# A change to a kernel

A Trainium2 kernel in raw Bass. Each change is traced through the code before it is run; then its result is given, and at the end why.

## The kernel

This version passes the check below. Parts that the changes do not touch are left out, as marked.

~~~python
from contextlib import ExitStack
import numpy as np
import concourse.bass as bass
from concourse import mybir
F32 = mybir.dt.float32
F32R = mybir.dt.float32r
ALU = mybir.AluOpType
ACT = mybir.ActivationFunctionType
AX = mybir.AxisListType
P = 128
SEQS, T, D = 16, 256, 256
NT = T // P
KC = D // P
HEADS, DH = 8, 64
INNER = HEADS * DH
IC = INNER // P
CTX, CD = 77, 192
LAYERS = 2
ITEMS = LAYERS * SEQS
HID = int(D * 4 * 2 / 3)
FC = -(-HID // P)
TAIL = HID - (FC - 1) * P
TAIL_G = 64
W1C = 2 * (FC - 1) + 1
QKV = 3 * INNER
EPS = 1e-5
# ... lines 27 to 29 left out
MASKED = -1e30
FAR = 3e38
# ... lines 32 to 39 stand in the diff
    base = (half + 0.4 * DH) / (1.4 * DH)
    power = (np.arange(T, dtype=np.float32) - T // 2) / float(WINDOW // 2)
    scale = (base[None, :] ** power[:, None]).astype(np.float32)
    cos, sin = np.cos(freq.astype(np.float32)), np.sin(freq.astype(np.float32))
    q = scale * np.float32(QK_SCALE)
# ... lines 45 to 54 left out
    return np.eye(P, dtype=np.float32)
def at(n, per, k):
    if isinstance(n, int):
        return n * per + k
    i, c = n
    return i * (2 * per) + (c * per + k)
def of_parity(n):
    return 16 * (n // 2 + 1) if isinstance(n, int) else n[0] * 16 + 16 * (n[1] // 2 + 1)
def plus(n, d):
    return n + d if isinstance(n, int) else (n[0], n[1] + d)
def index(n):
    return n if isinstance(n, int) else n[0] * 2 + n[1]
def later(n):
    return not (isinstance(n, int) and n == 0)
def build(nc, x, ctx_in, xwq, xwk, xwv, xwo, xbo, wqkv, qsc, ksc, wo, lng, lnb, w1, b1, w2, b2, rope, mask, ident, out):
    ctx = ExitStack()
    with ctx:
        def sb(name, shape, dt=F32, where=ctx):
            return where.enter_context(nc.sbuf_tensor(name, shape, dt))
        def sem(name):
            return ctx.enter_context(nc.semaphore(name))
        y_dram = nc.dram_tensor("y_state", (SEQS, P, NT, D), F32, kind="Internal").ap()
        x1_dram = nc.dram_tensor("x1_state", (SEQS, P, NT, D), F32, kind="Internal").ap()
        pb = ctx.enter_context(nc.psum_tensor("pb", [P, 8, 512], F32))
        ones_at = sb("ones_at", [P, P])
        id_f = ones_at[:]
        mask_t = sb("mask_t", [P, 2, P])
        half_neg = sb("half_neg", [P, 2 * HEADS])
        eps_t = sb("eps_t", [P, NT])
        cos_t = sb("cos_t", [P, LAYERS, NT, 2, DH])
        sin_t = sb("sin_t", [P, LAYERS, NT, 2, DH])
# ... lines 86 to 89 left out
        wqkv_hi = sb("wqkv_hi", [P, KC, QKV], F32R)
        wqkv_lo = sb("wqkv_lo", [P, KC, QKV], F32R)
        wo_hi = sb("wo_hi", [P, IC, D], F32R)
        wo_lo = sb("wo_lo", [P, IC, D], F32R)
        w1_hi = sb("w1_hi", [P, KC, W1C, P], F32R)
        w1_lo = sb("w1_lo", [P, KC, W1C, P], F32R)
        w2_hi = sb("w2_hi", [P, FC, D], F32R)
# ... lines 97 to 102 stand in the diff
        x_mv = sb("x_mv", [P, 2, NT, 2])
        x_ve = sb("x_ve", [P, 2, NT])
        x_rs = sb("x_rs", [P, 2, NT])
        X = ExitStack()
        rope_raw = sb("rope_raw", [P, 2, NT, 2, DH], where=X)
        bo_t = sb("bo_t", [P, D], where=X)
# ... lines 109 to 124 stand in the diff
        x_nm = sb("x_nm", [P, XUNITS, 4], where=X)
        x_sum = sb("x_sum", [P, XUNITS, 4], where=X)
        x_inv = sb("x_inv", [P, XUNITS, 4], where=X)
        xo_hi = sb("xo_hi", [P, IC, D], F32R, X)
        xo_lo = sb("xo_lo", [P, IC, D], F32R, X)
# ... lines 130 to 135 stand in the diff
        r_sin = sb("r_sin", [P, NT, 2 * INNER], where=L)
        n_sq = sb("n_sq", [P, NT, 2 * HEADS], where=L)
        n_cl = sb("n_cl", [P, NT, 2 * HEADS], where=L)
        n_inv = sb("n_inv", [P, NT, 2 * HEADS], where=L)
        qk_t = sb("qk_t", [P, 2, IC, T], where=L)
# ... lines 141 to 161 left out
        qk_sq = sb("qk_sq", [P, 2 * INNER], where=L)
        x_cur = sb("x_cur", [P, NT, D], where=L)
        x_res = sb("x_res", [P, NT, D], where=L)
        x_orig = sb("x_orig", [P, NT, D], where=L)
        xt_hi = sb("xt_hi", [P, 2 * T + 1], F32R, L)
# ... lines 167 to 183 stand in the diff
        x_ptr, x_ptc, x_av = sem("x_ptr"), sem("x_ptc"), sem("x_av")
        x_ohi, x_olo, x_wo = sem("x_ohi"), sem("x_olo"), sem("x_wo")
        x_res1, y_bst, y_bmv, y_eps, y_rst, y_norm = [sem(n) for n in (
            "x_res1", "y_bst", "y_bmv", "y_eps", "y_rst", "y_norm")]
        x1_store, y_store = sem("x1_store"), sem("y_store")
        tail_w, tail_load = sem("tail_w"), sem("tail_load")
# ... lines 190 to 201 left out
        dve_bst, dve_bmv, pool_eps, pool_rst, dve_h = [sem(n) for n in ("dve_bst", "dve_bmv", "pool_eps", "pool_rst", "dve_h")]
        pe_ht, act_h, dve_hhi, dve_hlo = sem("pe_ht"), sem("act_h"), sem("dve_hhi"), sem("dve_hlo")
        pe_w1, act_gelu, dve_hg, dve_hghi, pool_hglo = [sem(n) for n in ("pe_w1", "act_gelu", "dve_hg", "dve_hghi", "pool_hglo")]
        pe_w2, dve_x2 = sem("pe_w2"), sem("dve_x2")
        CONSTS = 0
        x_rows = x.rearrange("s (t p) d -> s p t d", p=P)
# ... lines 208 to 221 stand in the diff
            b = None if whole and not 1 <= g <= SEQS else plus(g, -1)
            d = None if whole and g < 2 else plus(g, -2)
            return a, b, d, (g if whole else g[1]) % 2
        def l_iterations(eng, run, between):
            for layer in range(LAYERS):
# ... lines 227 to 247 left out
        S_BANK = [3, 4, 3, 4, 3, 4]
        PT_BANK = [5, 7, 5, 7, 5, 2]
        QT_BANK = [5, 4, 1, 2]
# ... lines 251 to 260 left out
        block = ctx.enter_context(nc.Block())
        @block.sync
        def _(sp):
            nonlocal CONSTS
# ... lines 265 to 284 stand in the diff
            ]
            for layer in range(LAYERS):
# ... lines 287 to 296 left out
            CONSTS = 16 * len(consts)
            def load_b(layer):
                sp.dma_start(raw_b[:, 0:IC * D].rearrange("p (c n) -> p c n", c=IC),
                             wo[layer].rearrange("(c p) n -> p c n", p=P)).then_inc(raw_b_in, 16)
                sp.dma_start(raw_b[:, IC * D:(IC + FC) * D].rearrange("p (c n) -> p c n", c=FC),
                             w2[layer].rearrange("(c p) n -> p c n", p=P)).then_inc(raw_b_in, 16)
            def load_qkv(layer):
                sp.dma_start(raw_a[:].rearrange("p (c n) -> p c n", c=KC),
                             wqkv[layer].rearrange("(c p) n -> p c n", p=P)).then_inc(raw_a_in, 16)
# ... lines 306 to 344 stand in the diff
                sp.wait_ge(w_lo, WEIGHT["w20" if layer == 0 else "w21"])
                sp.dma_start(w2_hi[rest, FC - 1].bitcast(F32), w2_lo[rest, FC - 1].bitcast(F32)).then_inc(tail_w, 16)
# ... lines 347 to 359 left out
            def run_l(g, layer=None):
                a, b, c, d, par = l_roles(g)
                if has_next(a):
                    sp.wait_ge(pe_xt, at(a, 1, 1))
                    sp.dma_start(x_cur[:], one(y_dram, seq_of(plus(a, 1), layer))).then_inc(cur_load, 16)
# ... lines 365 to 371 stand in the diff
                    if b is not None:
                        sp.dma_start(x_res[:], one(y_dram, seq_of(b, layer))).then_inc(res_load, 16)
                    if layer_of(c, layer) == LAYERS - 1:
                        if later(plus(c, -SEQS)):
                            sp.wait_ge(pool_x1b, at(plus(c, -1), 1, 1))
                        sp.dma_start(x_orig[:], one(x1_dram, seq_of(c, layer))).then_inc(orig_load, 16)
                if d is not None:
# ... lines 379 to 381 left out
                    dst = out_rows if layer_of(d, layer) == LAYERS - 1 else y_dram
# ... lines 383 to 391 left out
        def _(pe):
            def bank(b):
                return pb[:, b]
            def split_product(dst, pairs):
                for n, (s_hi, s_lo, m_hi, m_lo) in enumerate(pairs):
                    for k, (s, m) in enumerate(((s_hi, m_hi), (s_hi, m_lo), (s_lo, m_hi))):
                        mm = pe.matmul(dst, s, m, start=(n == 0 and k == 0),
                                       stop=(n == len(pairs) - 1 and k == 2))
                return mm
            def turn_x(n):
                pe.wait_ge(cur_load, at(n, 16, 16))
                for c in range(KC):
                    for t in range(NT):
# ... lines 405 to 432 stand in the diff
                pe.wait_ge(x_pn, at(b, XUNITS, u + 1))
                if u >= 2:
                    pe.wait_ge(x_ptc, at(b, XUNITS, u - 1))
                for k in range(4):
                    mm = pe.transpose(pb[0:CTX, u % 2, k * P:k * P + P], x_p[:, u, k, :], id_f)
                mm.then_inc(x_ptr, 1)
            def x_values(b, par, t):
# ... lines 440 to 442 left out
                for k in range(4):
                    for odd in range(2):
                        h = 2 * k + odd
                        r, col = odd * DH, (k % 2) * T + t * P
                        mm = pe.matmul(pb[r:r + DH, 6 + k // 2, col:col + P], x_v[0:CTX, par, h * DH:h * DH + DH],
                                       x_pt[0:CTX, 2 * t + odd, k, :], start=True, stop=True)
                mm.then_inc(x_av, 1)
            def x_out(a, d):
                if isinstance(d, int) and d == 0:
# ... lines 452 to 459 stand in the diff
                                       [(xo_hi_t[:, c, rows], xo_lo_t[:, c, rows], xo_hi[:, c], xo_lo[:, c])
                                        for c in range(IC)])
                mm.then_inc(x_wo, 1)
            def x_queries(a):
                pe.wait_ge(x_thi, at(a, 1, 1))
                pe.wait_ge(x_tlo, at(a, 1, 1))
                for c in range(IC):
                    cols = slice(c * P, c * P + P)
                    mm = split_product(pb[:, 4 + c // 2, (c % 2) * T:(c % 2) * T + T],
                                       [(xq_hi[:, k, cols], xq_lo[:, k, cols], xn_hi[:, k], xn_lo[:, k])
# ... lines 470 to 492 stand in the diff
                if isinstance(g, int) and g == SEQS + 1:
                    turn_x(0)
                if d is not None:
                    x_out(a, d)
                if a is not None:
                    x_queries(a)
                if b is not None:
                    x_scores(b, was, 1)
                    x_probs(b, 0)
# ... lines 502 to 520 stand in the diff
                if (t, part) == (0, 1):
                    pe.wait_ge(act_xhi, at(a, 1, 1))
# ... lines 523 to 535 left out
                cols = slice(part * INNER, part * INNER + INNER)
                mm = split_product(bank(b), [(xt_hi[:, c * T + t * P:c * T + t * P + P],
# ... lines 538 to 540 left out
            def turn_h(b, c):
# ... lines 542 to 544 left out
                for k in range(KC):
                    for t in range(NT):
                        mm = pe.transpose(pb[:, 3, k * T + t * P:k * T + t * P + P], h_n[:, t, k * P:k * P + P], id_f)
# ... lines 548 to 669 left out
            def run_l(g, layer=None):
# ... lines 671 to 732 left out
                    turn_qk(a, b, c, 3)
                if b is not None:
# ... lines 735 to 741 stand in the diff
        @block.scalar
# ... lines 743 to 772 stand in the diff
                    act.wait_ge(x_ptr, at(plus(b, -1), XUNITS, u + 1))
                for k in range(4):
                    e = nc.scalar.activation(x_p[:, u, k, :], pb[:, 2 + u % 2, k * P:k * P + CTX], ACT.Exp,
                                             bias=x_nm[:, u, k:k + 1], scale=1.0, accum_out=x_sum[:, u, k:k + 1])
                e.then_inc(x_exp, 1)
            def x_probs_copy(b, u):
                act.wait_ge(x_ptr, at(b, XUNITS, u + 1))
                nc.scalar.activation(x_pt[0:CTX, u].rearrange("p k n -> p (k n)"), pb[0:CTX, u % 2],
                                     ACT.Copy).then_inc(x_ptc, 1)
            def run_x(g):
# ... lines 783 to 809 stand in the diff
                    x_probs_copy(b, 2)
                    x_probs_copy(b, 3)
                    act.wait_ge(x_av, at(b, NT, NT))
                    for k in range(2):
                        nc.scalar.activation(xo_hi_t[:, 2 * k:2 * k + 2].rearrange("p c t -> p (c t)"), pb[:, 6 + k],
# ... lines 815 to 825 stand in the diff
                nc.scalar.activation(dst, pb[:, 3].rearrange("p (c t) -> p c t", c=KC), ACT.Copy).then_inc(act_xhi, 1)
            def square(a, t, part):
# ... lines 828 to 875 left out
            def copy_qk(a, k):
                act.wait_ge(pe_qkt, at(a, 4, k + 1))
                nc.scalar.activation(qk_t[:, k // 2, 2 * (k % 2):2 * (k % 2) + 2].rearrange("p c t -> p (c t)"),
                                     pb[:, QT_BANK[k]], ACT.Copy).then_inc(act_qkt, 1)
            def next_weights(g, m):
# ... lines 881 to 887 stand in the diff
                                             raw_a[:].rearrange("p (c n) -> p c n", c=KC)[:, :, cols], ACT.Copy)
                    if m == 2:
                        e.then_inc(w_hi, 1)
                if g == SEQS + 1 and m == 0:
                    act.wait_ge(raw_b_in, 64)
# ... lines 893 to 950 left out
            def between(g):
# ... lines 952 to 958 stand in the diff
        @block.vector
        def _(dve):
            def split_lo(name, src, hi, lo):
                dve.wait_ge(w_hi, WEIGHT[name])
                nc.vector.tensor_tensor(lo, src, hi.bitcast(F32), ALU.subtract).then_inc(w_lo, 1)
# ... lines 964 to 988 left out
            def x_turned_lo(a):
                dve.wait_ge(x_thi, at(a, 1, 1))
                nc.vector.tensor_tensor(xn_lo[:].rearrange("p c t -> p (c t)"), pb[:, 0],
                                        xn_hi[:].rearrange("p c t -> p (c t)").bitcast(F32),
                                        ALU.subtract).then_inc(x_tlo, 1)
            def x_maxes(b, u):
                dve.wait_ge(x_s, at(b, XUNITS, u + 1))
                nc.vector.tensor_reduce(x_nm[:, u], pb[:, 2 + u % 2].rearrange("p (k n) -> p k n", k=4)[:, :, 0:CTX],
                                        AX.X, ALU.max, negate=True).then_inc(x_max, 1)
            def x_norm_probs(b, u):
                dve.wait_ge(x_exp, at(b, XUNITS, u + 1))
                nc.vector.reciprocal(x_inv[:, u], x_sum[:, u]).then_inc(x_rec, 1)
# ... lines 1001 to 1016 stand in the diff
                    x_norm_probs(b, 0)
# ... lines 1018 to 1037 left out
                if d is not None:
# ... lines 1039 to 1042 left out
                    for t in range(NT):
                        e = nc.vector.tensor_scalar(y_x[:, t], x1_x[:, t], x_mv[:, 1, t, 0:1], x_rs[:, 1, t:t + 1],
                                                    ALU.subtract, ALU.mult)
                    e.then_inc(y_norm, 1)
                if b is not None:
                    x_norm_probs(b, 2)
                if ahead:
# ... lines 1050 to 1060 stand in the diff
                        hi = xo_hi_t[:, 2 * k:2 * k + 2].rearrange("p c t -> p (c t)")
                        nc.vector.tensor_tensor(xo_lo_t[:, 2 * k:2 * k + 2].rearrange("p c t -> p (c t)"), pb[:, 6 + k],
# ... lines 1063 to 1080 stand in the diff
                if later(c):
                    dve.wait_ge(pool_x1b, at(plus(c, -1), 1, 1))
# ... lines 1083 to 1174 left out
            def run_l(g, layer=None):
# ... lines 1176 to 1252 left out
                if isinstance(g, int) and g == SEQS - 1:
                    split_lo("qkv1", raw_a[:].rearrange("p (c n) -> p c n", c=KC), wqkv_hi[:], wqkv_lo[:])
                if isinstance(g, int) and g == SEQS + 2:
                    split_lo("w21", raw_b[:, IC * D:].rearrange("p (c n) -> p c n", c=FC), w2_hi[:], w2_lo[:])
            def between(g):
# ... lines 1258 to 1272 stand in the diff
                pool.wait_ge(s_eps, at(n, 1, 1))
                nc.gpsimd.tensor_tensor(out, eps_out, half_neg[:, 0:NT], ALU.pow).then_inc(s_out, 1)
            def x_bias_rows(a, par):
                pool.wait_ge(x_load[par], of_parity(a))
                nc.gpsimd.tensor_tensor(x_b[:, par], x_in[:, par], bo_t[:].unsqueeze(1).broadcast_to([P, NT, D]),
                                        ALU.add).then_inc(x_bias, 1)
            def run_x(g):
                a, b, d, par = x_roles(g)
# ... lines 1281 to 1297 stand in the diff
                pool.wait_ge(dve_cl, at(a, NT, t + 1))
                nc.gpsimd.tensor_tensor(n_inv[:, t], n_cl[:, t], half_neg[:], ALU.pow).then_inc(pool_inv, 1)
# ... lines 1300 to 1345 left out
def kernel(x, ctx_768, L0_xattn_Wq, L0_xattn_Wk, L0_xattn_Wv, L0_xattn_Wo, L0_xattn_bo, L0_ffn_wqkv, L0_ffn_q_scale,
# ... lines 1347 to 1349 left out
    def rows_padded(w, rows):
        w = np.asarray(w)
        p = np.zeros(w.shape[:-2] + (rows,) + w.shape[-1:], w.dtype)
        p[..., :w.shape[-2], :] = w
        return p
# ... lines 1355 to 1358 left out
    for m in range(FC):
        n = P if m < FC - 1 else TAIL
        for part in range(2):
            src = slice(part * HID + m * P, part * HID + m * P + n)
            chunk, to = (2 * m + part, 0) if m < FC - 1 else (W1C - 1, part * TAIL_G)
            w1_p[:, :, chunk, to:to + n] = w1[:, :, src]
            b1_p[:, to:to + n, part, m] = b1[:, src]
    w2 = rows_padded(L0_ffn_w2, FC * P)
    tail = w2[:, HID - TAIL:HID]
    w2[:, HID:HID + TAIL] = tail
    w2[:, HID + TAIL + 1:HID + 2 * TAIL + 1] = tail
# ... lines 1370 to 1378 stand in the diff
        "w1": w1_p.reshape(LAYERS, D, W1C * P), "b1": b1_p,
        "w2": w2, "b2": np.asarray(L0_ffn_b2)[0],
# ... lines 1381 to 1391 left out
~~~

## The check

Each version is built for the chip and then run in the instruction-level simulator with its race detector on. The run must end, and the outputs must be finite and agree with the reference within bounds. A version can fail by a data race, a semaphore race, a deadlock, NaN or inf, wrong values, a read of memory that it has not written, or a refusal by the build. The simulator fills memory that was never written with NaN and refuses most reads of bytes that still belong to an earlier tile. The race detector takes semaphore waits and drains, with what follows from them, as order. Queue order serves between TensorE's matmuls and transposes, except in the row-tile case below; on another engine it does not order a compute instruction's write after an earlier compute instruction's read, whatever the distance. It also counts as data races, when nothing orders them, two engines on one PSUM bank and 32-partition quadrant, reads included; two matmuls from different row tiles of one tiling mode into one bank and quadrant; and two Pool instructions in which different Q7 cores both read or both write the same 16 partitions, the cores being counted from each operand's start partition. A wait on an engine's compute instruction covers its earlier compute instructions. Most reads of SBUF or PSUM bytes last written under another tensor's name are refused, padding included.

## Change 1, to the kernel above

~~~diff
--- before.py
+++ after.py
@@ -32,8 +32,11 @@
 UNITS = 6
 XUNITS = 4
 SHIFT_PIECES = [(0, 112), (112, 15)]
+GROUP = 4
+GROUPS = SEQS // GROUP
+GCTX = GROUP * CTX
 WEIGHT = {name: n + 1 for n, name in enumerate(
-    ["xq", "xo", "wo0", "w20", "qkv0", "w10", "qkv1", "wo1", "w11", "w21"])}
+    ["xq", "xk", "xv", "xo", "wo0", "w20", "q0", "k0", "v0", "w10a", "w10b", "w10c", "qkv1", "wo1", "w11", "w21"])}
 def rope_tables():
     half = np.arange(0, DH, 2, dtype=np.float32)
     freq = np.arange(T, dtype=np.float32)[:, None] * (1.0 / 10000.0 ** (half / DH))[None, :]
@@ -97,6 +100,8 @@
         w2_lo = sb("w2_lo", [P, FC, D], F32R)
         raw_a = sb("raw_a", [P, KC * QKV])
         raw_b = sb("raw_b", [P, (IC + FC) * D])
+        xk_raw = raw_a[:, 2 * KC * INNER:3 * KC * INNER].rearrange("p (c n) -> p c n", c=2)
+        xv_raw = raw_b[:, 0:2 * INNER].rearrange("p (c n) -> p c n", c=2)
         x2 = sb("x2", [P, 2, NT, D])
         x1_x, y_x = x2[:, 0], x2[:, 1]
         x_st = sb("x_st", [P, 2, NT, 6])
@@ -109,16 +114,12 @@
         sc_t = sb("sc_t", [P, LAYERS, 2, 2, DH], where=X)
         xq_hi = sb("xq_hi", [P, KC, INNER], F32R, X)
         xq_lo = sb("xq_lo", [P, KC, INNER], F32R, X)
-        xk_w = sb("xk_w", [P, 2, INNER], where=X)
-        xv_w = sb("xv_w", [P, 2, INNER], where=X)
         x_in = sb("x_in", [P, 2, NT, D], where=X)
-        c_in = sb("c_in", [P, 2, D], where=X)
         xn = sb("xn", [P, NT, D], where=X)
         xn_hi = sb("xn_hi", [P, KC, T], F32R, X)
         xn_lo = sb("xn_lo", [P, KC, T], F32R, X)
-        c_t = sb("c_t", [P, 2, CTX], where=X)
         xq_t = sb("xq_t", [P, 2, IC, T], where=X)
-        xk_t = sb("xk_t", [P, 2, IC, CTX], where=X)
+        xk_t = sb("xk_t", [P, 2, IC, GCTX], where=X)
         x_v = sb("x_v", [P, 2, INNER], where=X)
         x_p = sb("x_p", [P, XUNITS, 4, CTX], where=X)
         x_pt = sb("x_pt", [P, XUNITS, 4, P], where=X)
@@ -130,6 +131,13 @@
         xo_hi_t = sb("xo_hi_t", [P, IC, T], F32R, X)
         xo_lo_t = sb("xo_lo_t", [P, IC, T], F32R, X)
         x_b = sb("x_b", [P, 2, NT, D], where=X)
+        xk_hi = sb("xk_hi", [P, 2, INNER], F32R, X)
+        xk_lo = sb("xk_lo", [P, 2, INNER], F32R, X)
+        xv_hi = sb("xv_hi", [P, 2, INNER], F32R, X)
+        xv_lo = sb("xv_lo", [P, 2, INNER], F32R, X)
+        c_hi = sb("c_hi", [P, 2, 2, GCTX], F32R, X)
+        c_lo = sb("c_lo", [P, 2, GCTX], F32R, X)
+        c_raw = sb("c_raw", [P, 2, GCTX], where=X)
         X.close()
         L = ctx.enter_context(ExitStack())
         r_cos = sb("r_cos", [P, NT, 2 * INNER], where=L)
@@ -167,17 +175,19 @@
         xt_lo = sb("xt_lo", [P, 2 * T + 1], F32R, L)
         id_in, const_in = sem("id_in"), sem("const_in")
         raw_a_in, raw_b_in = sem("raw_a_in"), sem("raw_b_in")
+        xq_in, xk_in, xv_in, bo_in = sem("xq_in"), sem("xk_in"), sem("xv_in"), sem("bo_in")
         w_hi, w_lo = sem("w_hi"), sem("w_lo")
         const_made = sem("const_made")
         zero_made = sem("zero_made")
-        x_load, c_load = [sem(f"x_load{u}") for u in range(2)], [sem(f"c_load{u}") for u in range(2)]
+        norm_made = sem("norm_made")
+        x_load, c_load = [sem(f"x_load{u}") for u in range(2)], sem("c_load")
         x_bst, x_bmv = sem("x_bst"), sem("x_bmv")
         x_eps, x_rst = sem("x_eps"), sem("x_rst")
         x_norm = sem("x_norm")
         x_bias = sem("x_bias")
-        x_tr, c_tr = sem("x_tr"), sem("c_tr")
+        x_tr = sem("x_tr")
         x_thi, x_tlo = sem("x_thi"), sem("x_tlo")
-        c_cp = sem("c_cp")
+        c_rounded, c_rest = sem("c_rounded"), sem("c_rest")
         x_pq, x_pk, x_pv = sem("x_pq"), sem("x_pk"), sem("x_pv")
         x_cq, x_ck, x_cv = sem("x_cq"), sem("x_ck"), sem("x_cv")
         x_s, x_max, x_exp, x_rec, x_pn = sem("x_s"), sem("x_max"), sem("x_exp"), sem("x_rec"), sem("x_pn")
@@ -208,14 +218,11 @@
         out_rows = out.rearrange("s (t p) d -> s p t d", p=P)
         def one(t, n):
             return t[bass.ds(n, 1)].rearrange("o p t d -> p (o t) d")
-        def x_iterations(eng, run):
-            for g in range(3):
+        def x_iterations(run):
+            for g in range(SEQS + 2):
                 run(g)
-            with eng.Fori(1, SEQS // 2 - 1) as i:
-                for u in range(2):
-                    run((i, u + 1))
-            for g in range(SEQS - 1, SEQS + 2):
-                run(g)
+        def next_keys(a):
+            return ((a - 1) // GROUP + 1, (a - 1) % GROUP) if a is not None and 1 <= a <= SEQS - GROUP else None
         def x_roles(g):
             whole = isinstance(g, int)
             a = None if whole and g >= SEQS else g
@@ -265,20 +272,24 @@
             def load_x(n):
                 par = (n if isinstance(n, int) else n[1]) % 2
                 sp.dma_start(x_in[:, par], one(x_rows, index(n))).then_inc(x_load[par], 16)
-                sp.dma_start(c_in[0:CTX, par, 0:CD],
-                             ctx_in[bass.ds(index(n), 1)].rearrange("o s d -> s (o d)")).then_inc(c_load[par], 16)
-            sp.wait_ge(zero_made, 1)
+            def load_c(group):
+                if group:
+                    sp.wait_ge(c_rest, group)
+                sp.dma_start(c_raw[:], ctx_in[:, :, group * GCTX:(group + 1) * GCTX].rearrange("c p n -> p c n")).then_inc(c_load, 16)
+            def load_kv(w, to, done):
+                sp.dma_start(to, w.rearrange("(c p) n -> p c n", p=P)).then_inc(done, 16)
             load_x(0)
             sp.dma_start(ones_at[:], ident).then_inc(id_in, 16)
             sp.dma_start(raw_a[:, 0:KC * INNER].rearrange("p (c n) -> p c n", c=KC),
-                         xwq.rearrange("(c p) n -> p c n", p=P)).then_inc(raw_a_in, 16)
+                         xwq.rearrange("(c p) n -> p c n", p=P)).then_inc(xq_in, 16)
+            load_kv(xwk, xk_raw, xk_in)
+            load_c(0)
+            load_kv(xwv, xv_raw, xv_in)
+            load_x(1)
+            sp.dma_start(bo_t[:], xbo.partition_broadcast(P)).then_inc(bo_in, 16)
             sp.dma_start(raw_a[:, KC * INNER:KC * INNER + IC * D].rearrange("p (c n) -> p c n", c=IC),
                          xwo.rearrange("(c p) n -> p c n", p=P)).then_inc(raw_a_in, 16)
-            load_x(1)
             consts = [
-                (xk_w[:], xwk.rearrange("(c p) n -> p c n", p=P)),
-                (xv_w[:], xwv.rearrange("(c p) n -> p c n", p=P)),
-                (bo_t[:], xbo.partition_broadcast(P)),
                 (mask_t[:], mask),
                 (rope_raw[:], rope),
                 (b2_t[:], b2.partition_broadcast(P)),
@@ -306,39 +317,40 @@
             def load_w1(layer):
                 sp.dma_start(raw_a[:, 0:KC * W1C * P].rearrange("p (c n) -> p c n", c=KC),
                              w1[layer].rearrange("(c p) n -> p c n", p=P)).then_inc(raw_a_in, 16)
-            load_b(0)
             def run_x(g):
                 a, b, d, par = x_roles(g)
+                if g == 0:
+                    load_c(1)
+                    sp.wait_ge(w_lo, WEIGHT["xv"])
+                    load_b(0)
+                if g in (GROUP, 2 * GROUP):
+                    load_c(g // GROUP + 1)
                 if d is not None:
-                    sp.wait_ge(x_res1, at(d, 1, 1))
-                    sp.dma_start(one(x1_dram, index(d)), x1_x).then_inc(x1_store, 16)
-                    sp.wait_ge(y_norm, at(d, 1, 1))
-                    sp.dma_start(one(y_dram, index(d)), y_x).then_inc(y_store, 16)
-                if not isinstance(g, int) or g < SEQS - 2:
-                    sp.wait_ge(x_norm, at(a, 1, 1))
-                    sp.wait_ge(x_bias, at(a, 1, 1))
-                    sp.wait_ge(c_tr, at(a, 1, 1))
-                    load_x(plus(a, 2))
-                if isinstance(g, int) and g == 0:
+                    sp.wait_ge(x_res1, d + 1)
+                    sp.dma_start(one(x1_dram, d), x1_x).then_inc(x1_store, 16)
+                    sp.wait_ge(y_norm, d + 1)
+                    sp.dma_start(one(y_dram, d), y_x).then_inc(y_store, 16)
+                if g < SEQS - 2:
+                    sp.wait_ge(x_norm, a + 1)
+                    sp.wait_ge(x_bias, a + 1)
+                    load_x(a + 2)
+                if g == 0:
                     sp.wait_ge(w_lo, WEIGHT["xo"])
                     load_qkv(0)
-                if isinstance(g, int) and g == 1:
-                    sp.wait_ge(w_lo, WEIGHT["qkv0"])
+                if g == 4:
+                    sp.wait_ge(w_lo, WEIGHT["w20"])
+                    load_b(1)
+                if g == 6:
+                    sp.wait_ge(w_lo, WEIGHT["v0"])
                     load_w1(0)
-                    load_b(1)
-                if isinstance(g, int) and g == SEQS - 1:
+                if g == SEQS - 1:
                     sp.wait_ge(y_store, 16 * (SEQS - 2))
+                    sp.wait_ge(x_pv, SEQS)
                     sp.dma_start(x_cur[:], one(y_dram, 0)).then_inc(cur_load, 16)
                     sp.dma_start(x_res[:], one(y_dram, 0)).then_inc(res_load, 16)
-                    sp.wait_ge(w_lo, WEIGHT["w10"])
+                    sp.wait_ge(w_lo, WEIGHT["w10c"])
                     load_qkv(1)
-            for g in range(3):
-                run_x(g)
-            with sp.Fori(1, SEQS // 2 - 2) as i:
-                for u in range(2):
-                    run_x((i, u + 1))
-            for g in range(SEQS - 3, SEQS + 2):
-                run_x(g)
+            x_iterations(run_x)
             second, third = slice(TAIL, 2 * TAIL), slice(2 * TAIL + 1, 3 * TAIL + 1)
             rest = slice(TAIL, 2 * TAIL + 1)
             def tail_weights(layer):
@@ -365,7 +377,7 @@
                 if isinstance(d, int) and d == SEQS:
                     tail_weights(1)
                 if isinstance(g, int) and g == 2:
-                    sp.wait_ge(zero_made, 2)
+                    sp.wait_ge(zero_made, 1)
                 if c is not None:
                     sp.wait_ge(dve_x1, at(c, 1, 1))
                     shift_down(c)
@@ -405,28 +417,24 @@
                         mm = pe.transpose(pb[:, 3, c * T + t * P:c * T + t * P + P], x_cur[:, t, c * P:c * P + P], id_f)
                 mm.then_inc(pe_xt, 1)
             pe.wait_ge(id_in, 16)
-            def x_turn(a, par):
+            def x_turn(a):
                 pe.wait_ge(x_norm, at(a, 1, 1))
                 for c in range(KC):
                     for t in range(NT):
                         mm = pe.transpose(pb[:, 0, c * T + t * P:c * T + t * P + P], xn[:, t, c * P:c * P + P], id_f)
                 mm.then_inc(x_tr, 1)
-                pe.wait_ge(c_load[par], of_parity(a))
-                for c in range(2):
-                    mm = pe.transpose(pb[:, 1, c * P:c * P + CTX], c_in[0:CTX, par, c * P:c * P + P],
-                                      id_f[0:CTX, 0:CTX])
-                mm.then_inc(c_tr, 1)
             def x_scores(b, par, t):
                 if t == 0:
                     pe.wait_ge(x_cq, at(b, 2, 2))
-                    pe.wait_ge(x_ck, at(b, 1, 1))
+                    pe.wait_ge(x_ck, IC * (b // GROUP + 1))
                 else:
                     pe.wait_ge(x_exp, at(b, XUNITS, 2))
                 for k in range(4):
                     for odd in range(2):
                         r = odd * DH
                         mm = pe.matmul(pb[:, 2 + odd, k * P:k * P + CTX], xq_t[r:r + DH, par, k, t * P:t * P + P],
-                                       xk_t[r:r + DH, par, k, :], start=True, stop=True)
+                                       xk_t[r:r + DH, b // GROUP % 2, k, b % GROUP * CTX:(b % GROUP + 1) * CTX],
+                                       start=True, stop=True)
                         if k == 3:
                             mm.then_inc(x_s, 1)
             def x_probs(b, u):
@@ -452,8 +460,6 @@
                     pe.wait_ge(w_lo, WEIGHT["xo"])
                 pe.wait_ge(x_ohi, at(d, 2, 2))
                 pe.wait_ge(x_olo, at(d, 2, 2))
-                if a is not None:
-                    pe.wait_ge(c_cp, at(a, 1, 1))
                 for t in range(NT):
                     rows = slice(t * P, t * P + P)
                     mm = split_product(pb[:, 1, t * D:t * D + D],
@@ -470,23 +476,29 @@
                                         for k in range(KC)])
                     if c % 2:
                         mm.then_inc(x_pq, 1)
-            def x_keys_values(a):
-                if isinstance(a, int) and a == 0:
-                    pe.wait_ge(const_in, CONSTS)
-                pe.wait_ge(c_cp, at(a, 1, 1))
-                for c in range(IC):
-                    for k in range(2):
-                        mm = pe.matmul(pb[:, 6, c * P:c * P + CTX], xk_w[:, k, c * P:c * P + P], c_t[:, k, :],
-                                       start=(k == 0), stop=(k == 1))
-                mm.then_inc(x_pk, 1)
-                for k in range(2):
-                    mm = pe.matmul(pb[0:CTX, 7, :], c_t[:, k, :], xv_w[:, k, :], start=(k == 0), stop=(k == 1))
-                mm.then_inc(x_pv, 1)
+            def over_context(dst, pairs):
+                for k, (s, m) in enumerate(pairs):
+                    mm = pe.matmul(dst, s, m, start=(k == 0), stop=(k == 4))
+                return mm
+            def x_keys(group, c, b):
+                pe.wait_ge(c_rest, group + 1)
+                u, cols = group % 2, slice(c * P, c * P + P)
+                over_context(pb[:, b, 0:GCTX], [(xk_hi[:, 0, cols], c_hi[:, u, 0]), (xk_hi[:, 0, cols], c_lo[:, u]),
+                                                (xk_lo[:, 0, cols], c_hi[:, u, 0]), (xk_hi[:, 1, cols], c_hi[:, u, 1]),
+                                                (xk_lo[0:DH, 1, cols], c_hi[0:DH, u, 1])]).then_inc(x_pk, 1)
+            def x_values_of(a):
+                if a == 0:
+                    pe.wait_ge(w_lo, WEIGHT["xv"])
+                u, cols = a // GROUP % 2, slice(a % GROUP * CTX, (a % GROUP + 1) * CTX)
+                over_context(pb[0:CTX, 7, :], [(c_hi[:, u, 0, cols], xv_hi[:, 0]), (c_hi[:, u, 0, cols], xv_lo[:, 0]),
+                                               (c_lo[:, u, cols], xv_hi[:, 0]), (c_hi[:, u, 1, cols], xv_hi[:, 1]),
+                                               (c_hi[0:DH, u, 1, cols], xv_lo[0:DH, 1])]).then_inc(x_pv, 1)
+            FIRST_KEYS = [2, 3, 1, 6]
             def run_x(g):
                 a, b, d, par = x_roles(g)
                 was = 1 - par
                 if isinstance(g, int) and g == 0:
-                    x_turn(0, 0)
+                    x_turn(0)
                     pe.wait_ge(w_lo, WEIGHT["xq"])
                 if b is not None:
                     x_scores(b, was, 0)
@@ -502,19 +514,26 @@
                     if d is not None:
                         pe.wait_ge(x_res1, at(d, 1, 1))
                     x_probs(b, 1)
-                if a is not None:
-                    x_keys_values(a)
+                if a == 0:
+                    pe.wait_ge(w_lo, WEIGHT["xk"])
+                    for c in range(IC):
+                        x_keys(0, c, FIRST_KEYS[c])
+                if next_keys(a):
+                    x_keys(*next_keys(a), 6)
+                if a is not None:
+                    x_values_of(a)
                 if b is not None:
                     x_probs(b, 2)
                     x_probs(b, 3)
+                    if next_keys(a):
+                        pe.wait_ge(x_ck, IC + a)
                     if a is not None:
-                        pe.wait_ge(x_ck, at(a, 1, 1))
                         pe.wait_ge(x_cv, at(a, 1, 1))
                     for t in range(NT):
                         x_values(b, was, t)
                 if a is not None and not (isinstance(a, int) and a == SEQS - 1):
-                    x_turn(plus(a, 1), 1 - par)
-            x_iterations(pe, run_x)
+                    x_turn(plus(a, 1))
+            x_iterations(run_x)
             QKV_BANK = {(0, 0): 0, (0, 1): 1, (0, 2): 2, (1, 0): 0, (1, 1): 1, (1, 2): 2}
             def project(a, d, t, part):
                 b = QKV_BANK[t, part]
@@ -735,7 +754,8 @@
                     out_product(b, 1)
             def between(g):
                 if g == 0:
-                    pe.wait_ge(w_lo, WEIGHT["w10"])
+                    pe.wait_ge(w_lo, WEIGHT["w10c"])
+                    pe.wait_ge(zero_made, 1)
                 elif g == SEQS:
                     pe.wait_ge(w_lo, WEIGHT["qkv1"])
             l_iterations(pe, run_l, between)
@@ -743,30 +763,32 @@
         def _(act):
             def split_hi(name, src, dst):
                 nc.scalar.activation(dst, src, ACT.Copy).then_inc(w_hi, 1)
-            act.wait_ge(raw_a_in, 32)
-            split_hi("xq", raw_a[:, 0:KC * INNER].rearrange("p (c n) -> p c n", c=KC), xq_hi[:])
-            split_hi("xo", raw_a[:, KC * INNER:KC * INNER + IC * D].rearrange("p (c n) -> p c n", c=IC), xo_hi[:])
-            def split_third(g, m):
-                if not isinstance(g, int) or not 1 <= g <= 2:
-                    return
-                if g == 1:
+            def layer_weights(g):
+                if g == 2:
+                    act.wait_ge(raw_b_in, 32)
+                    split_hi("wo0", raw_b[:, 0:IC * D].rearrange("p (c n) -> p c n", c=IC), wo_hi[:])
+                if g == 3:
+                    split_hi("w20", raw_b[:, IC * D:].rearrange("p (c n) -> p c n", c=FC), w2_hi[:])
+                if 4 <= g < 7:
+                    act.wait_ge(raw_a_in, 32)
+                    cols = slice((g - 4) * INNER, (g - 3) * INNER)
+                    split_hi("qkv"[g - 4] + "0", raw_a[:].rearrange("p (c n) -> p c n", c=KC)[:, :, cols], wqkv_hi[:, :, cols])
+                if 8 <= g < 11:
                     act.wait_ge(raw_a_in, 48)
-                    cols = slice(m * INNER, m * INNER + INNER)
-                    e = nc.scalar.activation(wqkv_hi[:, :, cols], raw_a[:].rearrange("p (c n) -> p c n", c=KC)[:, :, cols],
-                                             ACT.Copy)
-                else:
-                    act.wait_ge(raw_a_in, 64)
-                    chunks = slice(m * 4, min(m * 4 + 4, W1C))
-                    e = nc.scalar.activation(w1_hi[:, :, chunks], raw_a[:, 0:KC * W1C * P].rearrange(
-                        "p (c m n) -> p c m n", c=KC, n=P)[:, :, chunks], ACT.Copy)
-                if m == 2:
-                    e.then_inc(w_hi, 1)
+                    chunks = slice((g - 8) * 4, min((g - 7) * 4, W1C))
+                    split_hi("w10" + "abc"[g - 8], raw_a[:, 0:KC * W1C * P].rearrange(
+                        "p (c m n) -> p c m n", c=KC, n=P)[:, :, chunks], w1_hi[:, :, chunks])
+            def c_round(group):
+                act.wait_ge(c_load, 16 * (group + 1))
+                if group >= 2:
+                    act.wait_ge(x_pv, GROUP * (group - 1))
+                nc.scalar.activation(c_hi[:, group % 2], c_raw[:], ACT.Copy).then_inc(c_rounded, 1)
             def x_turned(a):
                 act.wait_ge(x_tr, at(a, 1, 1))
                 nc.scalar.activation(xn_hi[:].rearrange("p c t -> p (c t)"), pb[:, 0], ACT.Copy).then_inc(x_thi, 1)
-                act.wait_ge(c_tr, at(a, 1, 1))
-                nc.scalar.activation(c_t[:], pb[:, 1, 0:2 * P].rearrange("p (c n) -> p c n", c=2)[:, :, 0:CTX],
-                                     ACT.Copy).then_inc(c_cp, 1)
+            def copy_keys(group, c, b):
+                act.wait_ge(x_pk, IC * group + c + 1)
+                nc.scalar.activation(xk_t[:, group % 2, c], pb[:, b, 0:GCTX], ACT.Copy).then_inc(x_ck, 1)
             def x_exps(b, u):
                 act.wait_ge(x_max, at(b, XUNITS, u + 1))
                 if later(b):
@@ -783,27 +805,33 @@
                 a, b, d, par = x_roles(g)
                 if isinstance(g, int) and g == 0:
                     x_turned(0)
+                    act.wait_ge(xq_in, 16)
+                    split_hi("xq", raw_a[:, 0:KC * INNER].rearrange("p (c n) -> p c n", c=KC), xq_hi[:])
+                    act.wait_ge(xk_in, 16)
+                    split_hi("xk", xk_raw, xk_hi[:])
+                    c_round(0)
+                    act.wait_ge(xv_in, 16)
+                    split_hi("xv", xv_raw, xv_hi[:])
                 if b is not None:
                     x_exps(b, 0)
                     x_exps(b, 1)
-                split_third(g, 0)
                 if a is not None:
                     for k in range(2):
                         act.wait_ge(x_pq, at(a, 2, k + 1))
                         nc.scalar.activation(xq_t[:, par, 2 * k:2 * k + 2].rearrange("p c t -> p (c t)"), pb[:, 4 + k],
                                              ACT.Copy, scale=DH ** -0.5).then_inc(x_cq, 1)
-                split_third(g, 1)
+                layer_weights(g)
                 if b is not None:
                     x_exps(b, 2)
                     x_probs_copy(b, 0)
-                split_third(g, 2)
-                if b is not None:
                     x_exps(b, 3)
                     x_probs_copy(b, 1)
-                if a is not None:
-                    act.wait_ge(x_pk, at(a, 1, 1))
-                    nc.scalar.activation(xk_t[:, par], pb[:, 6].rearrange("p (c n) -> p c n", c=IC)[:, :, 0:CTX],
-                                         ACT.Copy).then_inc(x_ck, 1)
+                if a == 0:
+                    for c in range(IC):
+                        copy_keys(0, c, (2, 3, 1, 6)[c])
+                if next_keys(a):
+                    copy_keys(*next_keys(a), 6)
+                if a is not None:
                     act.wait_ge(x_pv, at(a, 1, 1))
                     nc.scalar.activation(x_v[0:CTX, par], pb[0:CTX, 7], ACT.Copy).then_inc(x_cv, 1)
                 if b is not None:
@@ -815,11 +843,13 @@
                                              ACT.Copy).then_inc(x_ohi, 1)
                 if a is not None and not (isinstance(a, int) and a == SEQS - 1):
                     x_turned(plus(a, 1))
-                if isinstance(g, int) and g == 0:
-                    act.wait_ge(raw_b_in, 32)
-                    split_hi("wo0", raw_b[:, 0:IC * D].rearrange("p (c n) -> p c n", c=IC), wo_hi[:])
-                    split_hi("w20", raw_b[:, IC * D:].rearrange("p (c n) -> p c n", c=FC), w2_hi[:])
-            x_iterations(act, run_x)
+                if g == 0:
+                    act.wait_ge(raw_a_in, 16)
+                    split_hi("xo", raw_a[:, KC * INNER:KC * INNER + IC * D].rearrange("p (c n) -> p c n", c=IC), xo_hi[:])
+                    c_round(1)
+                if g in (GROUP, 2 * GROUP):
+                    c_round(g // GROUP + 1)
+            x_iterations(run_x)
             def x_hi(n):
                 act.wait_ge(pe_xt, at(n, 1, 1))
                 dst = shifted(xt_hi)
@@ -881,7 +911,7 @@
                 if not isinstance(g, int):
                     return
                 if g == SEQS - 1 and m < 3:
-                    act.wait_ge(raw_a_in, 80)
+                    act.wait_ge(raw_a_in, 64)
                     act.wait_ge(pe_qkv, 6 * SEQS)
                     cols = slice(m * INNER, m * INNER + INNER)
                     e = nc.scalar.activation(wqkv_hi[:, :, cols],
@@ -952,7 +982,7 @@
                 if g == 0:
                     x_hi(0)
                 elif g == SEQS + 2:
-                    act.wait_ge(raw_a_in, 96)
+                    act.wait_ge(raw_a_in, 80)
                     act.wait_ge(pe_w1, FC * SEQS)
                     split_hi("w11", raw_a[:, 0:KC * W1C * P].rearrange("p (c m n) -> p c m n", c=KC, n=P), w1_hi[:])
             l_iterations(act, run_l, between)
@@ -1001,16 +1031,45 @@
                 dve.wait_ge(x_rec, at(b, XUNITS, u + 1))
                 nc.vector.tensor_tensor(x_p[:, u], x_p[:, u], x_inv[:, u].unsqueeze(2).broadcast_to([P, 4, CTX]),
                                         ALU.mult).then_inc(x_pn, 1)
+            def layer_weights(g):
+                if g == 2:
+                    split_lo("wo0", raw_b[:, 0:IC * D].rearrange("p (c n) -> p c n", c=IC), wo_hi[:], wo_lo[:])
+                if g == 3:
+                    split_lo("w20", raw_b[:, IC * D:].rearrange("p (c n) -> p c n", c=FC), w2_hi[:], w2_lo[:])
+                if 4 <= g < 7:
+                    cols = slice((g - 4) * INNER, (g - 3) * INNER)
+                    split_lo("qkv"[g - 4] + "0", raw_a[:].rearrange("p (c n) -> p c n", c=KC)[:, :, cols],
+                             wqkv_hi[:, :, cols], wqkv_lo[:, :, cols])
+                if 8 <= g < 11:
+                    chunks = slice((g - 8) * 4, min((g - 7) * 4, W1C))
+                    split_lo("w10" + "abc"[g - 8], raw_a[:, 0:KC * W1C * P].rearrange(
+                        "p (c m n) -> p c m n", c=KC, n=P)[:, :, chunks], w1_hi[:, :, chunks], w1_lo[:, :, chunks])
+                if g == 12:
+                    dve.wait_ge(const_in, CONSTS)
+                    for layer in range(LAYERS):
+                        for j, tab in enumerate((cos_t, sin_t)):
+                            nc.vector.tensor_tensor(
+                                tab[:, layer].rearrange("p t j d -> p t (j d)"),
+                                rope_raw[:, j].rearrange("p t j d -> p t (j d)"),
+                                sc_t[:, layer, j].rearrange("p j d -> p (j d)").unsqueeze(1).broadcast_to([P, NT, 2 * DH]),
+                                ALU.mult).then_inc(const_made, 1)
+            def c_rests(group):
+                u = group % 2
+                dve.wait_ge(c_rounded, group + 1)
+                nc.vector.tensor_tensor(c_lo[:, u], c_raw[:, 0], c_hi[:, u, 0].bitcast(F32), ALU.subtract)
+                nc.vector.tensor_tensor(c_hi[DH:P, u, 1], c_raw[DH:P, 1], c_hi[DH:P, u, 1].bitcast(F32),
+                                        ALU.subtract).then_inc(c_rest, 1)
             def run_x(g):
                 a, b, d, par = x_roles(g)
                 ahead = a is not None and not (isinstance(a, int) and a == SEQS - 1)
-                if isinstance(g, int) and g == 0:
+                if g == 0:
                     x_stats(0, 0)
                     x_normed(0, 0)
+                    x_turned_lo(0)
                     split_lo("xq", raw_a[:, 0:KC * INNER].rearrange("p (c n) -> p c n", c=KC), xq_hi[:], xq_lo[:])
-                    x_turned_lo(0)
-                    split_lo("xo", raw_a[:, KC * INNER:KC * INNER + IC * D].rearrange("p (c n) -> p c n", c=IC), xo_hi[:],
-                             xo_lo[:])
+                    split_lo("xk", xk_raw, xk_hi[:], xk_lo[:])
+                    c_rests(0)
+                    split_lo("xv", xv_raw, xv_hi[:], xv_lo[:])
                 if b is not None:
                     x_maxes(b, 0)
                     x_maxes(b, 1)
@@ -1050,11 +1109,7 @@
                     x_normed(plus(a, 1), 1 - par)
                 if b is not None:
                     x_norm_probs(b, 3)
-                if isinstance(g, int) and g == 1:
-                    split_lo("qkv0", raw_a[:].rearrange("p (c n) -> p c n", c=KC), wqkv_hi[:], wqkv_lo[:])
-                if isinstance(g, int) and g == 2:
-                    split_lo("w10", raw_a[:, 0:KC * W1C * P].rearrange("p (c m n) -> p c (m n)", c=KC, n=P),
-                             w1_hi[:].rearrange("p c m n -> p c (m n)"), w1_lo[:].rearrange("p c m n -> p c (m n)"))
+                layer_weights(g)
                 if b is not None:
                     for k in range(2):
                         dve.wait_ge(x_ohi, at(b, 2, k + 1))
@@ -1063,18 +1118,13 @@
                                                 hi.bitcast(F32), ALU.subtract).then_inc(x_olo, 1)
                 if ahead:
                     x_turned_lo(plus(a, 1))
-                if isinstance(g, int) and g == 0:
-                    dve.wait_ge(const_in, CONSTS)
-                    for layer in range(LAYERS):
-                        for j, tab in enumerate((cos_t, sin_t)):
-                            nc.vector.tensor_tensor(
-                                tab[:, layer].rearrange("p t j d -> p t (j d)"),
-                                rope_raw[:, j].rearrange("p t j d -> p t (j d)"),
-                                sc_t[:, layer, j].rearrange("p j d -> p (j d)").unsqueeze(1).broadcast_to([P, NT, 2 * DH]),
-                                ALU.mult).then_inc(const_made, 1)
-                    split_lo("wo0", raw_b[:, 0:IC * D].rearrange("p (c n) -> p c n", c=IC), wo_hi[:], wo_lo[:])
-                    split_lo("w20", raw_b[:, IC * D:].rearrange("p (c n) -> p c n", c=FC), w2_hi[:], w2_lo[:])
-            x_iterations(dve, run_x)
+                if g == 0:
+                    split_lo("xo", raw_a[:, KC * INNER:KC * INNER + IC * D].rearrange("p (c n) -> p c n", c=IC), xo_hi[:],
+                             xo_lo[:])
+                    c_rests(1)
+                if g in (GROUP, 2 * GROUP):
+                    c_rests(g // GROUP + 1)
+            x_iterations(run_x)
             def residual(c):
                 dve.wait_ge(pe_wo, at(c, 1, 1))
                 dve.wait_ge(res_load, at(c, 16, 16))
@@ -1258,15 +1308,13 @@
                 if g == 0:
                     dve.wait_ge(const_made, 2 * LAYERS)
                 elif g == 2:
-                    dve.wait_ge(zero_made, 2)
+                    dve.wait_ge(zero_made, 1)
             l_iterations(dve, run_l, between)
         @block.gpsimd
         def _(pool):
-            nc.gpsimd.memset(half_neg[:], -0.5)
-            nc.gpsimd.memset(eps_t[:], EPS)
-            nc.gpsimd.memset(xt_hi[:, T:T + 1].bitcast(F32), 0.0)
-            nc.gpsimd.memset(xt_lo[:, T:T + 1].bitcast(F32), 0.0)
-            nc.gpsimd.memset(c_in[:], 0.0).then_inc(zero_made, 1)
+            nc.gpsimd.memset(half_neg[:], -0.5).then_inc(norm_made, 1)
+            nc.gpsimd.memset(eps_t[:], EPS).then_inc(norm_made, 1)
+            pool.wait_ge(norm_made, 2)
             def deviation(var, eps_out, out, n, s_in, s_in_v, s_eps, s_out):
                 pool.wait_ge(s_in, s_in_v)
                 nc.gpsimd.tensor_tensor(eps_out, var, eps_t[:], ALU.add).then_inc(s_eps, 1)
@@ -1281,17 +1329,21 @@
                 ahead = a is not None and not (isinstance(a, int) and a == SEQS - 1)
                 if isinstance(g, int) and g == 0:
                     deviation(x_mv[:, 0, :, 1], x_ve[:, 0], x_rs[:, 0], 0, x_bmv, 1, x_eps, x_rst)
-                    pool.wait_ge(const_in, CONSTS)
-                    x_bias_rows(0, 0)
-                    x_bias_rows(1, 1)
                 if d is not None:
                     deviation(x_mv[:, 1, :, 1], x_ve[:, 1], x_rs[:, 1], d, y_bmv, at(d, 1, 1), y_eps, y_rst)
                 if ahead:
                     n = plus(a, 1)
                     deviation(x_mv[:, 0, :, 1], x_ve[:, 0], x_rs[:, 0], n, x_bmv, at(n, 1, 1), x_eps, x_rst)
+                if g == 0:
+                    pool.wait_ge(bo_in, 16)
+                    x_bias_rows(0, 0)
+                    x_bias_rows(1, 1)
                 if d is not None and not (isinstance(d, int) and d >= SEQS - 2):
                     x_bias_rows(plus(d, 2), par)
-            x_iterations(pool, run_x)
+            x_iterations(run_x)
+            pool.wait_ge(x_pv, SEQS)
+            nc.gpsimd.memset(xt_hi[:, T:T + 1].bitcast(F32), 0.0)
+            nc.gpsimd.memset(xt_lo[:, T:T + 1].bitcast(F32), 0.0)
             nc.gpsimd.memset(x1[:, 0, 1], 0.0)
             nc.gpsimd.memset(hg_hi[:, FC - 1].bitcast(F32), 1.0).then_inc(zero_made, 1)
             def inverse_norms(a, t):
@@ -1370,9 +1422,13 @@
     for row in (HID + TAIL, HID + 2 * TAIL + 1):
         w2[LAYERS - 1, row] = np.asarray(L0_ffn_b2)[LAYERS - 1]
     by_channel = lambda v: np.ascontiguousarray(np.asarray(v).reshape(LAYERS, KC, P).transpose(0, 2, 1))
+    def last_rows_twice(w):
+        w = np.asarray(w)
+        return np.concatenate([w, w[P:]])
+    ctx = last_rows_twice(np.asarray(ctx_768).transpose(2, 0, 1).reshape(CD, SEQS * CTX)).reshape(2, P, SEQS * CTX)
     arrays = {
-        "x": np.asarray(x), "ctx": np.asarray(ctx_768),
-        "xwq": np.asarray(L0_xattn_Wq), "xwk": rows_padded(L0_xattn_Wk, 2 * P), "xwv": rows_padded(L0_xattn_Wv, 2 * P),
+        "x": np.asarray(x), "ctx": ctx,
+        "xwq": np.asarray(L0_xattn_Wq), "xwk": last_rows_twice(L0_xattn_Wk), "xwv": last_rows_twice(L0_xattn_Wv),
         "xwo": np.asarray(L0_xattn_Wo), "xbo": np.asarray(L0_xattn_bo),
         "wqkv": np.asarray(L0_ffn_wqkv), "qsc": np.asarray(L0_ffn_q_scale), "ksc": np.asarray(L0_ffn_k_scale),
         "wo": np.asarray(L0_ffn_wo), "lng": by_channel(L0_ffn_ln_g), "lnb": by_channel(L0_ffn_ln_b),
~~~

### Trace

1. Hunks in order.
- Constants: `GROUP = 4`, `GCTX = 308`, and a longer `WEIGHT` list.
- Buffers: `xk_raw` and `xv_raw` become views of `raw_a`/`raw_b`. `xk_w`, `xv_w`, `c_in`, `c_t` go. `xk_t` holds a whole group per slot. `xk_hi`..`c_raw` are appended to X.
- Semaphores: `xq_in`, `xk_in`, `xv_in`, `bo_in`, `norm_made`, a single `c_load`, `c_rounded`, `c_rest`. `c_tr` and `c_cp` go.
- `x_iterations` unrolls 18 trips. SP loads are reordered.
- PE: context transposes go, keys are computed per group, the first group's in banks 2, 3, 1, 6, values per sequence in bank 7.
- ACT/DVE: weight splits spread over trips, plus `c_round` and `c_rests`.
- Pool: pad memsets move to the end, and `zero_made` counts only to 1.
- Host: context transposed, with rows 128..191 repeated.

2. Arithmetic. CD=192, so `last_rows_twice` gives 256 rows, where chunk 1 rows 64..127 repeat rows 0..63. `c_rests` subtracts on `c_hi[DH:P, u, 1]`, turning the repeat into the low part. Then `(xk_hi[:, 1], c_hi[:, u, 1])` is hi·hi plus hi·lo, and `xk_lo[0:DH, 1]` adds lo·hi. Chunk 0 has three terms. With `stop=(k == 4)`, the five products match. Values mirror this. The dropped lo·lo term is tiny.

3. Operand rules. 308 fp32 columns are 1232 bytes, inside one bank. Both DVE inputs and the output of the second subtraction start at partition 64, so quadrants agree. The K=64 product is row tile 0 of another tiling mode than the K=128 ones, so within these five products no two row tiles of one mode share the bank. A 77-column F32R stationary operand is new; the Trainium skill does not say it is refused.

4. Weight counts. DVE increments `w_lo` at g=0 in the order xq, xk, xv, xo; wo0 at 2; w20 at 3; q0,k0,v0 at 4..6; w10a..c at 8..10. That equals `WEIGHT` 1..12, and ACT's `w_hi` order is the same. `raw_a_in` without xq: xo 16, qkv0 32, w10 48, qkv1 64, w11 80; every ACT wait was lowered to match.

5. Do raw buffers get overwritten early? `xk_raw` is floats 2048..3071 of `raw_a`, after xq (0..1023) and xo (1024..2047). `load_qkv(0)` waits `WEIGHT["xo"]`=4, behind all three. `load_b(0)` waits xv=3 before replacing `xv_raw`. `load_b(1)` waits w20, and `load_w1(0)` waits v0 at g=6. DVE reaches v0 without needing anything SP issues after that wait. All ordered.

6. Context slots. `load_c(1)` waits `c_rest` 1, so `c_raw` has been read by DVE, and by ACT through `c_rounded`. Group 2 lands in slot 0: `c_round(2)` at the end of g=4 waits `x_pv` ≥ 4, the values of a=0..3, and key products of group 0 precede those on PE. `c_lo` is overwritten only after `c_rounded` 3, which follows that wait. Group 3 waits `x_pv` 8. SP issues `load_c(2)` at the top of g=4, so there is no cycle with ACT.

7. Key counts. `next_keys(1)`=(1,0), `next_keys(4)`=(1,3), `next_keys(12)`=(3,3). `x_ck` after trip a is 4+a, equal to `IC + a`. Scores of b=4 run at g=5 and want 8, supplied at a=4; b=15 wants 16, supplied at a=12. Slot reuse: at a=5 ACT writes `xk_t` slot 0 after `x_pk` 9, and PE issued scores of b=3 a trip earlier. That wait covers them.

8. Banks at g=0 to g=1. First keys in 2, 3, 1, 6 are read by ACT. The scores of b=0 wait `x_ck` ≥ 4 before PE touches 2 or 3 again, and so before probabilities in bank 1 and the next keys in 6. For bank 7, `x_values_of(1)` has no direct wait on `x_cv` 1. But `x_queries(1)` waits `x_thi` 2, which ACT raises in `x_turned(1)` after that copy. Closed there, replacing the lost `c_cp`.

9. Banks in a middle trip, g=6. `x_out` of d=4 waits `x_ohi` and `x_olo` 10, so ACT and DVE have finished with 6 and 7 before the key product and values reuse them. `pe.wait_ge(x_ck, IC + a)` and `x_cv` precede `x_values`. Bank 1 in `x_out` lost its `c_cp` wait, but the last probability copy precedes `x_ohi` on ACT.

10. Constants. PE no longer waits `const_in`. DVE waits it at g=12, and later DVE increments such as `x_max` carry the order to ACT and then onward. Pool's bias needs only `bo_t`, covered by `bo_in`. `norm_made` 2 covers Pool's own memsets.

11. X/L overlay. Summing X: the tensors through `x_b` take 79488 bytes, and the whole is 105728; before it was 82952. `xt_hi` used to be memset at the start, so it lay past 82952, and `x_cur`, loaded at g=15, likewise. They now overlay the appended context tensors. The last reader of those is the value product of a=15, and SP has `sp.wait_ge(x_pv, SEQS)` before loading `x_cur`/`x_res`. ACT's `x_hi(0)` follows `pe_xt`, which follows that load. Pool's last deviation follows `y_bmv` of d=15, which follows the final output product, so its memsets are late enough too.

12. Pad column. Pool's memset of column T and ACT's `x_hi(0)` write the same tensor. `shifted` is left out. The 2T+1 width and reads at `c * T` imply data in 0..T-1 and T+1..2T, so bytes are disjoint. PE waits `zero_made` 1 in `between(0)` before reading.

13. Space. Visible persistent tensors are about 100060 bytes: weights 67584, raw buffers 22528, x2 4096, tables and small ones the rest. With 105728 that is about 205800, plus four hidden lines, against about 212800. L's full size is left out, so this stays likely rather than proved.

14. Weighing. No printed line shows a fault. The riskiest new access is the `x_cur` load over the appended X tensors, closed by `sp.wait_ge(x_pv, SEQS)`; next is bank 7 at g=1, closed by the `x_thi` wait. Remaining doubt lies in the space sum, the pad column and the odd F32R width. The forecast is a pass.

Verdict before the run: it passes the check (chance of passing: 77 in 100).

### Result

The version passed the check. It also gave the right result on a Trainium2 chip.

## Why change 1 passed

A near version failed with a data race:

~~~text
RaceCondition: Single-core race (core 0)
READ(eps_t) without proper synchronization with prior op WRITE(eps_t) which is Pool instruction #6, but this READ is only synchronized with Pool instructions through #4.
Prior Instruction I-15413 :  PL Memset out=[dt.float32@eps_t_set:[[2, 128], [1, 2]]] mode=Const constant=925353388 
Current Instruction I-15415 :  PL TensorTensor wait:S[x_bmv]>=1 out=[dt.float32@x_ve_set:[[4, 128], [1, 2]]] in=[dt.float32@x_mv_set+1:[[8, 128], [2, 2]], dt.float32@eps_t_set:[[2, 128], [1, 2]]] op=AluOpType.add  update:S[x_eps]++1
~~~

From that version to this one:

~~~diff
--- before.py
+++ after.py
@@ -180,4 +180,5 @@
         const_made = sem("const_made")
         zero_made = sem("zero_made")
+        norm_made = sem("norm_made")
         x_load, c_load = [sem(f"x_load{u}") for u in range(2)], sem("c_load")
         x_bst, x_bmv = sem("x_bst"), sem("x_bmv")
@@ -1312,6 +1313,7 @@
         @block.gpsimd
         def _(pool):
-            nc.gpsimd.memset(half_neg[:], -0.5)
-            nc.gpsimd.memset(eps_t[:], EPS)
+            nc.gpsimd.memset(half_neg[:], -0.5).then_inc(norm_made, 1)
+            nc.gpsimd.memset(eps_t[:], EPS).then_inc(norm_made, 1)
+            pool.wait_ge(norm_made, 2)
             def deviation(var, eps_out, out, n, s_in, s_in_v, s_eps, s_out):
                 pool.wait_ge(s_in, s_in_v)
~~~

The easiest thing to lose was the order between Pool's opening memsets and Pool's first use of them. In the kernel before the change, the memset of `c_in` carried `.then_inc(zero_made, 1)` after the other memsets, and SP ran `sp.wait_ge(zero_made, 1)` before `load_x(0)`. That load fed the DVE statistics behind `x_bmv`, so Pool's wait on `x_bmv` brought the memsets with it. The change drops `c_in` and SP's wait.

The near version then had bare memsets. Its message names the pair: the Memset I-15413 into `eps_t` (constant 925353388, the bits of 1e-5) and the TensorTensor I-15415, which waits only `S[x_bmv]>=1` and is synchronized through Pool instruction #4, not #6. The order of the two instructions on Pool's queue did not count. By the check's rule only waits and drains, with what follows from them, give order outside TensorE.

In this version both memsets carry `.then_inc(norm_made, 1)`, and `pool.wait_ge(norm_made, 2)` stands before any `deviation`, so `eps_t` and `half_neg` are both covered. A run without the wait on `half_neg` alone: not run.

The trace in hindsight. The forecast was right. The deciding step is 10: "`norm_made` 2 covers Pool's own memsets" is the line the near version lacked, though the step does not say that the lost SP wait on `zero_made` made it necessary.

The recounts hold: `WEIGHT` 1 to 12, `raw_a_in` 16 to 80, X at 105728 bytes against 82952, and `x_ck` 8 and 16.

Step 11's overlay of `xt_hi` and `x_cur`, step 12's pad column and step 13's space rested on left-out lines. Step 3 left the 77-column F32R operand open. The result settles for this version that the build accepts the space and that operand, and that no race was found at the pad column.

To carry over. When a change removes a wait on a semaphore that Pool's opening memsets raised, check what else that wait ordered by a chain, including Pool's own later reads of the memset tiles. Then look for a wait on the memsets' own increments before the first such read.
